# A change to a kernel

A Trainium2 kernel in raw Bass. Each change is traced through the code before it is run; then its result is given, and at the end why.

## The inputs

The reference program's inputs, by name, type and shape:

~~~text
L0_attn_x: float32 [2, 1024, 128]
L0_attn_wq: float32 [128, 128]
L0_attn_bq: float32 [128]
L0_attn_wk: float32 [128, 128]
L0_attn_bk: float32 [128]
L0_attn_wv: float32 [128, 128]
L0_attn_bv: float32 [128]
L0_attn_wo: float32 [128, 128]
L0_attn_bo: float32 [128]
L0_ffn_w1_w: float32 [512, 128]
L0_ffn_w1_s: float32 [512]
L0_ffn_w2_w: float32 [512, 128]
L0_ffn_w2_s: float32 [512]
L0_ffn_h1_w: float32 [512, 512]
L0_ffn_h1_s: float32 [512]
L0_ffn_h2_w: float32 [512, 512]
L0_ffn_h2_s: float32 [512]
L0_ffn_w3_w: float32 [128, 512]
L0_ffn_w3_s: float32 [128]
~~~

## The kernel

This version passes the check below. Parts that the changes do not touch are left out, as marked.

~~~python
from contextlib import ExitStack
import concourse.bass as bass
from concourse import mybir
ALU = mybir.AluOpType
ACT = mybir.ActivationFunctionType
AX = mybir.AxisListType
F32 = mybir.dt.float32
F32R = mybir.dt.float32r
BF16 = mybir.dt.bfloat16
P = 128
B, L, D = 2, 1024, 128
H, DH = 16, 8
HID = 512
TOK = B * L
SCALE = 1.0 / H ** 0.5
EPS = 1e-5
C = 512
NC_ = TOK // C
HG = 4
NG = H // HG
G_ALL = B * NG
QC = L // C
ARENA = 16512
SLOT_BYTES = 16384
LATE_AT = ARENA + 6 * SLOT_BYTES + TOK * 4 + 3 * D * 4
U_ALL = G_ALL * QC
KT = L // P
PARTS = 3
HALVES = 2
ROWS = DH * HALVES * HALVES
GROUP = 64
MROWS = GROUP
TROWS = MROWS - PARTS
PAIR = HG // 2
QT = C // P
TURNS = HG * QT
LEAD = 9
THALF = 10
PER = 4
STEPS = PER * KT
ITERS = U_ALL // PER
LOAD_INC = [16 * 8, 16 * 4]
STORE_INC = 16 * HALVES
MROW_INC = 32
MT = HID // P
TILES = C // P
FIRST_BANKS, LATE_BANK = [7, 0, 6, 1], 5
MAX_BANK = 2
JOB_BANKS = [0, 1, 6, 7]
HALF = C // 2
HALVES_ALL = 2 * U_ALL * KT
SCORES = U_ALL * KT * HG
TAIL = (U_ALL * TURNS - TURNS - LEAD + 1) // 2 + 1
TURN_AT = {2 * KT * (w - 1) + THALF: w for w in range(1, U_ALL)}
def heads(n):
    return ((1, 0, 3, 2), (1, 3, 0, 2))[n // HG >= TAIL][n % HG]
# ... lines 57 to 59 left out
    def place(key):
        bank = order.pop(0)
        order.append(bank)
        plan[key] = bank, last.get(bank)
        last[bank] = key
# ... lines 65 to 84 left out
PLAN = bank_plan()
WO_BANK, X1T_BANK, INEXACT_BANK = [2, 3, 6, 7], [2, 4, 6, 7], 4
GATE_BANK, GELU_BANK = 0, 4
W3_BANK, BACK_BANK = [6, 6, 0, 6, 2], [7, 7, 1, 7, 3]
SLICE = {"w1": 0, "w2": 1, "h1": 2, "h2": 2 + MT, "w3": 2 + 2 * MT}
SLICES = 3 + 2 * MT
LATE = SLICES + TOK // P * D // HID
PIECE = LATE // (ITERS - 1)
FLAGGED = 8
W_STEPS = range(0, 2 * SLICES, 2)
STAGES = [(name, 2 * b + c) for b in range(B) for name in ("gate", "h1", "h2") for c in range(2)]
SLOT = dict(zip(STAGES, (0, 1, 2, 3, 0, 1, 2, 3, 0, 1, 2, 3)))
GELUS = [s for s in STAGES if s[0] != "gate"]
RING = 4
MOVES = [(0, 0, 8), (1, 0, 6), (1, 6, 7), (1, 7, 8)]
MOVED = [16 * HG * ((u1 - u0 + QC - 1) // QC) for _, u0, u1 in MOVES]
PIECES = [(0, 0, 4), (1, 0, 4), (2, 0, 4), (3, 0, 2), (3, 2, 4)]
JOBS = [("k", 0), ("k", 1), ("q", 0), ("q", 1), ("k", 2), ("k", 3), ("q", 2), ("q", 3)]
EARLY = 4
WARM, FILL = 9, 6
def head_of(t):
    return 2 * (t % 2) + t % TURNS // (2 * QT), t % TURNS // 2 % QT
def build(nc, xT, wqT, wkT, wvT, woT, bq, bk, bv, bo, late,
          w1s, w2s, h1s, h2s, w3s, k_dram, q_dram, den_dram, out):
    with ExitStack() as ctx:
        def sb(name, shape, dt=F32):
            return ctx.enter_context(nc.sbuf_tensor(name, shape, dt))
        def sem(name):
            return ctx.enter_context(nc.semaphore(name))
        arena = [sb(f"arena{n}", [P, PARTS * MT * TOK], BF16) for n in range(2)]
        xT_sb = sb("xT_sb", [P, TOK])
        wq_sb, wk_sb, wv_sb = (sb(f"w{n}_sb", [P, D]) for n in "qkv")
        wo_sb = wq_sb
        late_sb = sb("late_sb", [P, LATE, HID])
        w_sb = late_sb[:, 0:SLICES, :]
        xres = late_sb[:, SLICES:LATE, :].rearrange("p n (a d) -> p (n a) d", d=D)
        w_high = sb("w_high", [P, SLICES, HID])
        w_low = nc.alloc_sbuf_tensor_at("w_low", [P, SLICES, HID], F32, offset=LATE_AT)
        bq_sb, bk_sb = sb("bq_sb", [P, 1]), sb("bk_sb", [P, 1])
        bv_bc, bo_bc = (sb(n, [P, D]) for n in ("bv_bc", "bo_bc"))
        s3_sb = sb("s3_sb", [P, 1])
        s_sb = {n: sb(f"{n}_sb", [P, MT]) for n in ("w1s", "w2s", "h1s", "h2s")}
        ident, ident_bf = sb("ident", [P, P]), sb("ident_bf", [P, P], BF16)
        hid = [nc.alloc_sbuf_tensor_at(f"hid{n}", [P, HALVES, MT, C], F32, offset=at)
               for n, at in enumerate((ARENA, ARENA + SLOT_BYTES, ARENA + 2 * SLOT_BYTES, ARENA + 5 * SLOT_BYTES))]
        qx = nc.alloc_sbuf_tensor_at("qx", [P, 2, QC, PAIR, C], F32R, offset=ARENA)
        kx = nc.alloc_sbuf_tensor_at("kx", [P, 2, PAIR, L], F32R, offset=ARENA + 2 * QC * PAIR * C * 4)
        low = arena[0][:, 8 * PAIR * L:].bitcast(F32).rearrange("p (n t) -> p n t", n=2)
        attn = arena[1][:, 0:2 * U_ALL * C].bitcast(F32).rearrange("p (u c) -> p u c", c=C)
        probs = arena[1][:, 2 * U_ALL * C:].bitcast(F32).rearrange("p (s h c) -> p s h c", s=2, h=HG)
        prt = sb("prt", [P, 4 * TOK], BF16)
        high = prt[:, 0:4 * TOK].bitcast(F32).rearrange("p (n t) -> p n t", n=2)
        part = {n: (high[:, a], low[:, a]) for a, n in enumerate("qk")}
        proj = late_sb[:, 0:4, :]
        den = prt[:, 0:2 * TOK].bitcast(F32)
        x1T = prt[:, 2 * TOK:4 * TOK].bitcast(F32).rearrange("p (s j t) -> p s j t", s=2, j=HALVES)
        attn_c = xT_sb
        den_c = [sb(f"den_c{n}", [P, (u1 - u0) * C * HG // P]) for n, (_, u0, u1) in enumerate(MOVES)]
        v_sb = sb("v_sb", [P, G_ALL, KT, HG * DH])
        v_pad = sb("v_pad", [P, 2, KT, HG, 32])
        gate, zT = (v_pad[:, :, :, :, :].rearrange("p s k h e -> p (s k h e)")[:, n * 2 * C:(n + 1) * 2 * C]
                    .rearrange("p (s c) -> p s c", s=2) for n in range(2))
        negmax = sb("negmax", [P, 2, TURNS])
        zeros = sb("zeros", [P, TURNS])
        mrest = sb("mrest", [P, TURNS])
# ... lines 150 to 162 left out
        ps = ctx.enter_context(nc.psum_tensor("ps", [P, 8, C], F32))
        def turned(w):
            return ps[:, PLAN["max", w][0], :].bitcast(BF16)[:, 0:P]
# ... lines 166 to 171 left out
        rows_set = sem("rows_set")
        ones_set = sem("ones_set")
        ident_ready = sem("ident_ready")
        job_done = sem("job_done")
        v_proj = sem("v_proj")
        split_high = sem("split_high")
        split_low = sem("split_low")
        proj_ready = sem("proj_ready")
        split_late = sem("split_late")
        warm_set = sem("warm_set")
        k_first, q_first = sem("k_first"), sem("q_first")
        v_ready = sem("v_ready")
        k_out = [sem(f"k_out{b}") for b in range(B)]
        q_out = [sem(f"q_out{c}") for c in range(NC_)]
        rows_in = [[sem(f"rows_in{s}{c}") for c in range(QC)] for s in range(2)]
        v_staged = sem("v_staged")
        max_scores = sem("max_scores")
        max_taken = sem("max_taken")
        msplit_step = sem("msplit_step")
        max_split = sem("max_split")
# ... lines 192 to 232 left out
        def half(t):
            return t.bitcast(F32R)
        def tile_before(stage, m):
            n = STAGES.index(stage)
            if n == 0:
                return []
            name, c = STAGES[n - 1]
            if name == "gate":
                return [(gate_ready, c * MT + m + 1)]
            return [(gelu_ready, GELUS.index((name, c)) * MT + m + 1)]
        block = ctx.enter_context(nc.Block())
        @block.sync
        def _(sp):
            xT_c = xT.rearrange("p (c t) -> c p t", c=NC_)
            sp.dma_start(xT_sb[:, 0:C], xT_c[0]).then_inc(in_x[0], 16)
            sp.dma_start(bk_sb[:], bk).then_inc(in_bk, 16)
            sp.dma_start(xT_sb[:, C:2 * C], xT_c[1]).then_inc(in_x[1], 16)
            sp.dma_start(bq_sb[:], bq).then_inc(in_bq, 16)
            sp.dma_start(wv_sb[:], wvT).then_inc(in_v, 16)
            for c in range(2, NC_):
                sp.dma_start(xT_sb[:, c * C:(c + 1) * C], xT_c[c]).then_inc(in_x[c], 16)
            sp.dma_start(bv_bc[:], bv.partition_broadcast(P)).then_inc(in_v, 16)
            def store_k(b, j, g0, g1, done):
                rows = slice(g0 * HG * DH, g1 * HG * DH)
                sp.dma_start(k_dram[b * NG + g0:b * NG + g1, :, :, j].rearrange("g h d t -> (g h d) t"),
                             part["k"][j][rows, b * L:(b + 1) * L]).then_inc(done, 16)
            def store_q(c, i, g0, g1, done):
                b, qc = c // QC, c % QC
                rows = slice(g0 * HG * DH, g1 * HG * DH)
                sp.dma_start(q_dram[i, qc, b * NG + g0:b * NG + g1].rearrange("g h d j t -> (g h d) j t"),
                             part["q"][i][rows, c * C:(c + 1) * C].unsqueeze(1)
                             .broadcast_to([(g1 - g0) * HG * DH, HALVES, C])).then_inc(done, 16)
            def load_k(g, slot):
                for r in range(2):
                    for i in range(HALVES):
                        at = r * GROUP + i * HALVES * DH
                        src = k_dram[bass.ds(g, 1), r * PAIR:(r + 1) * PAIR].rearrange("o h d j t -> (o d j) h t")
                        sp.dma_start(kx[at:at + HALVES * DH, slot].bitcast(F32), src).then_inc(rows_in[slot][0], 16)
            def load_q(g, slot, qc):
                for r in range(2):
                    for i in range(HALVES):
                        at = r * GROUP + i * HALVES * DH
                        src = q_dram[i, qc, bass.ds(g, 1), r * PAIR:(r + 1) * PAIR]\
                            .rearrange("o h d j t -> (o d j) h t")
                        sp.dma_start(qx[at:at + HALVES * DH, slot, qc].bitcast(F32), src)\
                          .then_inc(rows_in[slot][qc], 16)
            def load_rows(g, slot):
                load_k(g, slot)
                load_q(g, slot, 0)
                load_q(g, slot, 1)
            def load_max(i, w):
                slot, qc = w // QC % 2, w % QC
                sp.wait_ge(max_copied, i * PER + w + 1)
                for r in range(2):
                    sp.dma_start(qx[r * GROUP + TROWS:r * GROUP + MROWS, slot, qc].bitcast(F32)
                                 .rearrange("i h t -> i (h t)"),
                                 mT[PARTS * TURNS // 2 * r:PARTS * TURNS // 2 * (r + 1), w % 2, :])\
                      .then_inc(mrow_in[w % 2], 16)
            sp.wait_ge(split_high, 2)
            store_k(0, 0, 0, 1, k_first)
            sp.wait_ge(split_low, 2)
            store_k(0, 1, 0, 1, k_first)
            sp.wait_ge(k_first, STORE_INC)
            load_k(0, 0)
            sp.wait_ge(split_low, 4)
            sp.wait_ge(rows_in[0][0], LOAD_INC[0])
            for i in range(HALVES):
                store_q(1, i, 0, NG, q_out[1])
            sp.wait_ge(q_out[1], STORE_INC)
            load_q(0, 0, 1)
            for j in range(HALVES):
                store_k(0, j, 1, NG, k_out[0])
            for i in range(HALVES):
                store_q(0, i, 1, NG, q_out[0])
            sp.wait_ge(k_out[0], STORE_INC)
            sp.wait_ge(q_out[0], STORE_INC)
            load_rows(1, 1)
            load_max(0, 0)
            sp.wait_ge(split_late, 2)
            for j in range(HALVES):
                store_k(1, j, 0, NG, k_out[1])
            for c in range(QC):
                sp.wait_ge(split_late, 3 + c)
                for i in range(HALVES):
                    store_q(QC + c, i, 0, NG, q_out[QC + c])
            sp.dma_start(bo_bc[:], bo.partition_broadcast(P)).then_inc(in_mid, 16)
            sp.wait_ge(job_done, len(JOBS))
            sp.dma_start(wo_sb[:], woT).then_inc(in_mid, 16)
            for dst, src in ((s3_sb[:], w3s),
                             (s_sb["w1s"][:], w1s), (s_sb["w2s"][:], w2s),
                             (s_sb["h1s"][:], h1s), (s_sb["h2s"][:], h2s)):
                sp.dma_start(dst, src).then_inc(in_ffn, 16)
            sp.wait_ge(k_out[1], STORE_INC)
            for c in (2, 3):
                sp.wait_ge(q_out[c], STORE_INC)
            with sp.Fori(0, ITERS - 1) as i:
                load_max(i, 1)
# ... lines 330 to 338 left out
            def gather(n):
                b, u0, u1 = MOVES[n]
                sp.wait_ge(unit_out, b * 8 + u1 + 1)
                for j in range(HG):
                    row = attn[32 * j + DH:32 * j + DH + 1, b * 8 + u0:b * 8 + u1, :]
                    sp.dma_start(den_c[n][32 * j:32 * j + 32, :],
                                 row.rearrange("o u c -> o (u c)").rearrange("o (x y) -> o x y", x=32))\
                      .then_inc(den_in[n], 16)
            def spread(n):
                b, u0, u1 = MOVES[n]
                sp.wait_ge(den_ready, n + 1)
                g0, g1 = u0 // QC, (u1 + QC - 1) // QC
                t0, t1 = (0, L) if u1 - u0 >= QC else (u0 % QC * C, u0 % QC * C + C)
                dram = den_dram[b, :, g0:g1, t0:t1]
                sp.dma_start(dram, den_c[n][:, :]).then_inc(den_out, 16)
                sp.wait_ge(den_out, 16 * n + 16)
                for g in range(g0, g1):
                    sp.dma_start(den[g * HG * DH:(g + 1) * HG * DH, b * L + t0:b * L + t1],
                                 dram[:, g - g0].unsqueeze(1).broadcast_to([HG, DH, t1 - t0]))\
                      .then_inc(den_back[n], 16)
            def move(n):
                b, u0, u1 = MOVES[n]
                sp.wait_ge(unit_out, b * 8 + u1 + 1)
                for g in range(u0 // QC, (u1 + QC - 1) // QC):
                    q0, q1 = max(u0, g * QC), min(u1, g * QC + QC)
                    for j in range(HG):
                        sp.dma_start(attn_c[(g * HG + j) * DH:(g * HG + j + 1) * DH,
                                            b * L + (q0 - g * QC) * C:b * L + (q1 - g * QC) * C],
                                     attn[32 * j:32 * j + DH, b * 8 + q0:b * 8 + q1, :]
                                     .rearrange("d u c -> d (u c)")).then_inc(moved[n], 16)
# ... lines 369 to 384 left out
            def store(n, c, t0, t1):
                sp.wait_ge(out_ready, n + 1)
                at = bass.ds(c * TILES + t0, t1 - t0)
                sp.dma_start(out_t[:, at, :], xres[:, at, :]).then_inc(out_in, 16)
            for n, (c, t0, t1) in enumerate(PIECES):
                store(n, c, t0, t1)
            sp.wait_ge(out_in, 16 * len(PIECES))
        @block.scalar
        def _(act):
            act.dma_start(wk_sb[:], wkT).then_inc(in_k, 16)
            act.dma_start(wq_sb[:], wqT).then_inc(in_q, 16)
            def warm(func):
                nc.scalar.activation(warmed[:], zeros[:, 0:1], func)
            act.wait_ge(zeros_set, 1)
            nc.scalar.activation(warmed[:], zeros[:, 0:1], ACT.Exp).then_inc(unit_out, 1)
            def bias(name):
                return (bq_sb if name == "q" else bk_sb)[:, 0:1]
            def store_q_first(i):
                act.dma_start(q_dram[i, 0, 0:1].rearrange("g h d j t -> (g h d) j t"),
                              part["q"][i][0:HG * DH, 0:C].unsqueeze(1).broadcast_to([HG * DH, HALVES, C]))\
                   .then_inc(q_first, 16)
            act.wait_ge(in_bk, 16)
            for n, (name, c) in enumerate(JOBS[:EARLY]):
                if n == 2:
                    act.wait_ge(in_bq, 16)
                act.wait_ge(job_done, n + 1)
                nc.scalar.activation(part[name][0][:, c * C:(c + 1) * C].bitcast(F32R), ps[:, JOB_BANKS[n], :],
                                     ACT.Identity, bias=bias(name)).then_inc(split_high, 1)
                if (name, c) == ("q", 0):
                    act.wait_ge(split_high, n + 1)
                    store_q_first(0)
            act.wait_ge(split_low, 3)
            store_q_first(1)
            act.wait_ge(q_first, STORE_INC)
            for r in range(2):
                for i in range(HALVES):
                    at = r * GROUP + i * HALVES * DH
                    act.dma_start(qx[at:at + HALVES * DH, 0, 0].bitcast(F32),
                                  q_dram[i, 0, 0, r * PAIR:(r + 1) * PAIR].rearrange("h d j t -> (d j) h t"))\
                       .then_inc(rows_in[0][0], 16)
            for n, (name, c) in enumerate(JOBS[EARLY:]):
                act.wait_ge(job_done, EARLY + n + 1)
                nc.scalar.activation(proj[:, n, :], ps[:, JOB_BANKS[n], :], ACT.Identity, bias=bias(name))\
                  .then_inc(proj_ready, 1)
                act.wait_ge(proj_ready, n + 1)
                nc.scalar.activation(part[name][0][:, c * C:(c + 1) * C].bitcast(F32R), proj[:, n, :],
                                     ACT.Copy).then_inc(split_high, 1)
            def exp(n):
                act.wait_ge(scores, n + 1)
                nc.scalar.activation(probs[:, n // HG % 2, heads(n), :], ps[:, PLAN["score", n][0], :], ACT.Exp,
                                     scale=SCALE).then_inc(exp_done, 1)
            attn_flat = arena[1][:, 0:2 * U_ALL * C].bitcast(F32)
            def copy_max(w):
                act.wait_ge(max_turned, w + 1)
                nc.scalar.activation(mT[:, w % 2, :], turned(w), ACT.Copy).then_inc(max_copied, 1)
            copy_max(0)
            for h in range(-2, HALVES_ALL):
# ... lines 442 to 446 left out
                if h // 2 - STEPS * (ITERS - 1) in W_STEPS and h % 2 == 1:
                    n = W_STEPS.index(h // 2 - STEPS * (ITERS - 1))
                    if n == 0:
                        act.wait_ge(in_w, 16 * (ITERS - 1))
                    nc.scalar.activation(half(w_high[:, n, :]), w_sb[:, n, :], ACT.Copy).then_inc(w_rounded, 1)
                if h > 0 and h % (2 * KT) == 2 * KT - 1:
                    act.wait_ge(pv_done, h // 2 + 1)
                    nc.scalar.activation(attn_flat[:, h // (2 * KT) * C:(h // (2 * KT) + 1) * C],
                                         ps[:, PLAN["pv", h // (2 * KT)][0], :], ACT.Copy).then_inc(unit_out, 1)
            def silu(c, m):
                n = c * MT + m
                act.wait_ge(tile_mm, STAGES.index(("gate", c)) * MT + m + 1)
                if n >= 2:
                    act.wait_ge(gated, n - 1)
                nc.scalar.activation(gate[:, m % 2, :], ps[:, GATE_BANK + 2 * (m % 2), :], ACT.Silu,
                                     scale=s_sb["w1s"][:, m:m + 1]).then_inc(silu_done, 1)
            def round_gate(c, m):
                act.wait_ge(gated, c * MT + m + 1)
                nc.scalar.activation(half(hid[SLOT["gate", c]][:, 0, m, :]), hf[:, m % RING, :],
                                     ACT.Copy).then_inc(gate_high, 1)
            def gelu(name, c, m):
                act.wait_ge(tile_mm, STAGES.index((name, c)) * MT + m + 1)
                for done, count in tile_before((name, c), m):
                    act.wait_ge(done, count)
                bank, scale = ps[:, GELU_BANK + m % 2, :], s_sb[name + "s"][:, m:m + 1]
                nc.scalar.activation(hf[:, m % RING, :], bank, ACT.Gelu, scale=scale).then_inc(gelu_done, 1)
                nc.scalar.activation(half(hid[SLOT[name, c]][:, 0, m, :]), bank, ACT.Gelu, scale=scale)\
                  .then_inc(gelu_done, 1)
            def scale_out(n):
                c, t0, t1 = PIECES[n]
                act.wait_ge(w3_done, n + 1)
                if n >= 2:
                    act.wait_ge(w3_back, n - 1)
                nc.scalar.activation(zT[:, n % 2, 0:(t1 - t0) * P], ps[:, W3_BANK[n], 0:(t1 - t0) * P], ACT.Identity,
                                     scale=s3_sb[:, 0:1]).then_inc(w3_scaled, 1)
            def gate_chunk(c):
                for m in range(MT):
                    silu(c, m)
                    if m > 0:
                        round_gate(c, m - 1)
            def gelu_chunk(name, c):
                for m in range(MT):
                    gelu(name, c, m)
            warm(ACT.Silu)
            act.wait_ge(in_ffn, 80)
            gate_chunk(0)
            round_gate(0, MT - 1)
# ... lines 494 to 513 left out
        def _(pool):
            nc.gpsimd.memset(zeros[:], 0.0).then_inc(zeros_set, 1)
            nc.gpsimd.memset(ones[:], 1.0).then_inc(ones_set, 1)
            pool.wait_ge(ones_set, 1)
            for slot in range(2):
                for r in range(2):
                    at = slice(r * GROUP + ROWS, (r + 1) * GROUP)
                    nc.gpsimd.memset(kx[at, slot].bitcast(F32), 1.0).then_inc(ones_set, 1)
                    pool.wait_ge(ones_set, slot * 2 + r + 2)
            nc.gpsimd.memset(power[:], -0.5).then_inc(ones_set, 1)
            nc.gpsimd.memset(v_pad[:], 1.0).then_inc(ones_set, 1)
            nc.gpsimd.memset(mpart[:], 0.0).then_inc(ones_set, 1)
            pool.wait_ge(ones_set, 8)
            nc.gpsimd.memset(ident[:], 1.0).then_inc(ident_ready, 1)
            pool.wait_ge(ident_ready, 1)
            nc.gpsimd.affine_select(out=ident[:], in_=ident[:], compare_op=ALU.is_equal, fill=0.0, base=0,
                                    pattern=[[-1, P]], channel_multiplier=1).then_inc(ident_ready, 1)
            pool.wait_ge(ident_ready, 2)
            nc.gpsimd.tensor_copy(ident_bf[:], ident[:]).then_inc(ident_ready, 1)
            pool.wait_ge(ident_ready, 3)
            def stage_v(g, slot):
                nc.gpsimd.tensor_copy(
                    v_pad[:, slot, :, :, 0:DH],
                    v_sb[:, :, :, :].rearrange("p g k (h d) -> p (g k) h d", h=HG)[:, bass.ds(g * KT, KT), :, :]
                ).then_inc(v_staged, 1)
            def split_max(i, w):
                m, rest = (t.rearrange("p (r n) -> p r n", r=2) for t in (negmax[:, w % 2, :], mrest[:]))
                none = zeros[:, :].rearrange("p (r n) -> p r n", r=2)
                parts = mpart[:, w % 2, 0:PARTS * TURNS].rearrange("p (r i n) -> p i r n", r=2, i=PARTS)
                done = i * (3 * PER) + 3 * w
                pool.wait_ge(max_taken, i * (PER * TURNS) + w * TURNS + TURNS)
                nc.gpsimd.tensor_tensor(parts[:, 0], m, none, ALU.add).then_inc(msplit_step, 1)
                pool.wait_ge(msplit_step, done + 1)
                nc.gpsimd.tensor_tensor(rest, m, parts[:, 0], ALU.subtract).then_inc(msplit_step, 1)
                pool.wait_ge(msplit_step, done + 2)
                nc.gpsimd.tensor_tensor(parts[:, 1], rest, none, ALU.add).then_inc(msplit_step, 1)
                pool.wait_ge(msplit_step, done + 3)
                nc.gpsimd.tensor_tensor(parts[:, 2], rest, parts[:, 1], ALU.subtract).then_inc(max_split, 1)
            pool.wait_ge(v_ready, 2)
            stage_v(0, 0)
            stage_v(1, 1)
            for n, (name, c) in enumerate(JOBS[EARLY:]):
                at = slice(c * C, (c + 1) * C)
                pool.wait_ge(split_high, EARLY + n + 1)
                nc.gpsimd.tensor_tensor(part[name][1][:, at], proj[:, n, :], part[name][0][:, at],
                                        ALU.subtract).then_inc(split_late, 1)
            split_max(0, 0)
            pool.wait_ge(v_ready, NC_)
            def left_w(n):
                pool.wait_ge(w_rounded, n + 1)
                nc.gpsimd.tensor_tensor(half(w_low[:, n, :]), w_sb[:, n, :], w_high[:, n, :],
                                        ALU.subtract).then_inc(w_left, 1)
            with pool.Fori(0, ITERS - 1) as i:
                split_max(i, 1)
                split_max(i, 2)
                pool.wait_ge(pv_done, i * STEPS + STEPS // 2)
                stage_v(i * 2 + 2, 0)
                split_max(i, 3)
                split_max(i, 4)
                pool.wait_ge(pv_done, i * STEPS + STEPS)
                stage_v(i * 2 + 3, 1)
            def rstds(n, slot, k):
                pool.wait_ge(var_ready, n + 1)
                nc.gpsimd.tensor_scalar(veps[:, slot, 0:k], mv[:, slot, 0:k, 1], EPS, None, ALU.add)\
                  .then_inc(pow_step, 1)
                pool.wait_ge(pow_step, n + 1)
                nc.gpsimd.tensor_tensor(rstd[:, slot, 0:k], veps[:, slot, 0:k], power[:, 0:k], ALU.pow)\
                  .then_inc(rstd_ready, 1)
            def left_gate(c):
                dst = hid[SLOT["gate", c]]
                for m in range(MT):
                    pool.wait_ge(gate_high, c * MT + m + 1)
                    nc.gpsimd.tensor_tensor(half(dst[:, 1, m, :]), hf[:, m % RING, :], dst[:, 0, m, :],
                                            ALU.subtract).then_inc(gate_ready, 1)
            for k in range(STEPS):
# ... lines 589 to 592 left out
                if k == KT:
                    pool.wait_ge(in_mid, 32)
                    nc.gpsimd.tensor_tensor(xres[:], xres[:],
                                            bo_bc[:, :].unsqueeze(1).broadcast_to([P, TOK // P, D]),
# ... lines 597 to 610 left out
        def _(dve):
            def split(n):
                name, c = JOBS[n]
                at = slice(c * C, (c + 1) * C)
                dve.wait_ge(split_high, n + 1)
                nc.vector.scalar_tensor_tensor(
                    out=part[name][1][:, at].bitcast(F32R), in0=ps[:, JOB_BANKS[n % 4], :],
                    scalar=(bq_sb if name == "q" else bk_sb)[:, 0:1], in1=part[name][0][:, at],
                    op0=ALU.add, op1=ALU.subtract).then_inc(split_low, 1)
            def no_rows(slot):
                for r in range(2):
                    at = slice(r * GROUP + ROWS, (r + 1) * GROUP)
                    nc.vector.memset(qx[at, slot].bitcast(F32), 0.0).then_inc(rows_set, 1)
            nc.vector.memset(hf[:, 0, 0:C // 2], 0.0).then_inc(warm_set, 1)
            no_rows(0)
            dve.wait_ge(in_bk, 16)
            dve.wait_ge(in_bq, 16)
            for n in range(EARLY):
                split(n)
            dve.wait_ge(in_v, 32)
            for c in range(NC_):
                dve.wait_ge(v_proj, c + 1)
                b, k0 = c // (NC_ // B), (c % (NC_ // B)) * TILES
                nc.vector.tensor_tensor(
                    v_sb[:, b * NG:(b + 1) * NG, k0:k0 + TILES, :],
                    ps[:, MAX_BANK + c, :].rearrange("p (t g e) -> p g t e", t=TILES, g=NG),
                    bv_bc[:, :].rearrange("p (g e) -> p g e", g=NG).unsqueeze(2)
                    .broadcast_to([P, NG, TILES, HG * DH]),
                    ALU.add).then_inc(v_ready, 1)
            no_rows(1)
            def turn(i, t):
                dve.wait_ge(max_scores, i * (PER * TURNS) + t + 1)
                if t % TURNS == 0 and t >= 2 * TURNS:
                    dve.wait_ge(max_split, i * PER + t // TURNS - 1)
                bank = MAX_BANK + 2 * (t % 2)
                h, q = head_of(t)
                nc.vector.tensor_reduce(negmax[:, t // TURNS % 2, h * QT + q:h * QT + q + 1],
                                        ps[:, bank:bank + 2, :], AX.XY, ALU.max, negate=True)\
                  .then_inc(max_taken, 1)
            for t in range(TURNS + LEAD):
# ... lines 651 to 655 left out
            def invert(n):
                dve.wait_ge(den_in[n], 64)
                nc.vector.reciprocal(den_c[n][:], den_c[n][:]).then_inc(den_ready, 1)
            def norm(c):
                if c == 0:
                    dve.wait_ge(den_back[0], 16 * NG)
                    dve.wait_ge(moved[0], MOVED[0])
                if c == QC:
                    dve.wait_ge(den_back[1], 16 * (NG - 1))
                    dve.wait_ge(moved[1], MOVED[1])
                if c >= QC:
# ... lines 667 to 671 left out
            def flag(n0, n1):
                dve.wait_ge(w_left, n1)
                nc.vector.tensor_scalar(nonzero[:, 0:n1 - n0, :], w_low[:, n0:n1, :], 0.0, None,
                                        ALU.not_equal).then_inc(flagged, 1)
# ... lines 676 to 688 left out
            def normalize(n, slot, dst):
                dve.wait_ge(rstd_ready, n + 1)
                for t in range(dst.shape[1]):
                    ins = nc.vector.tensor_scalar(dst[:, t, :], z[:, slot, t, :], mv[:, slot, t, 0:1],
                                                  rstd[:, slot, t:t + 1], ALU.subtract, ALU.mult)
                return ins
            def first_stats(c):
                dve.wait_ge(wo_done, c + 1)
                if c == 0:
                    dve.wait_ge(xres_ready, 1)
                statistics(c, c % 2, ps[:, WO_BANK[c], :], xres[:, c * TILES:(c + 1) * TILES, :])
            def first_apply(c):
                if c == 0:
                    dve.wait_ge(v_staged, G_ALL)
                normalize(c, c % 2, x1[:, c * TILES:(c + 1) * TILES, :]).then_inc(x1_ready, 1)
            def split_x1(c):
                bank = ps[:, X1T_BANK[c], :]
                dve.wait_ge(x1_turned, c + 1)
                if c >= 2:
                    dve.wait_ge(tile_mm, (STAGES.index(("gate", c - 2)) + 1) * MT)
                nc.vector.tensor_copy(half(x1T[:, c % 2, 0, :]), bank).then_inc(x1_split, 1)
                dve.wait_ge(x1_split, 2 * c + 1)
                nc.vector.tensor_tensor(half(x1T[:, c % 2, 1, :]), bank, x1T[:, c % 2, 0, :], ALU.subtract)\
                  .then_inc(x1_split, 1)
            def gate_tile(c, m):
                n = c * MT + m
                dve.wait_ge(silu_done, n + 1)
                for done, count in tile_before(("gate", c), m):
                    dve.wait_ge(done, count)
                nc.vector.scalar_tensor_tensor(
                    out=hf[:, m % RING, :], in0=ps[:, GATE_BANK + 2 * (m % 2) + 1, :],
                    scalar=s_sb["w2s"][:, m:m + 1], in1=gate[:, m % 2, :],
                    op0=ALU.mult, op1=ALU.mult).then_inc(gated, 1)
            def left_gelu(name, c, m):
                n, dst = GELUS.index((name, c)) * MT + m, hid[SLOT[name, c]]
                dve.wait_ge(gelu_done, 2 * n + 2)
                nc.vector.tensor_tensor(half(dst[:, 1, m, :]), hf[:, m % RING, :], dst[:, 0, m, :],
                                        ALU.subtract).then_inc(gelu_ready, 1)
# ... lines 727 to 778 left out
            def last_stats(n):
                c, t0, t1 = PIECES[n]
                dve.wait_ge(w3_back, n + 1)
                statistics(n + NC_, n % 2, ps[:, BACK_BANK[n], 0:(t1 - t0) * P],
                           x1[:, c * TILES + t0:c * TILES + t1, :])
            def last_apply(n):
                c, t0, t1 = PIECES[n]
                normalize(n + NC_, n % 2, xres[:, c * TILES + t0:c * TILES + t1, :]).then_inc(out_ready, 1)
# ... lines 787 to 808 left out
        def _(pe):
            def busy(n, bank, cols=C):
                for _ in range(n):
                    nc.tensor.matmul(ps[:, bank, 0:cols], nonzero[:, 0, 0:P], nonzero[:, 0, 0:cols],
                                     start=True, stop=True)
            def job(n):
                name, c = JOBS[n]
                pe.wait_ge(in_x[c], 16)
                if n >= EARLY:
                    pe.wait_ge(split_low, n - EARLY + 1)
                nc.tensor.matmul(ps[:, JOB_BANKS[n % 4], :], (wq_sb if name == "q" else wk_sb)[:],
                                 xT_sb[:, c * C:(c + 1) * C], start=True, stop=True).then_inc(job_done, 1)
# ... lines 821 to 826 left out
            job(2)
            job(3)
            pe.wait_ge(in_v, 32)
            for c in range(NC_):
                pe.wait_ge(in_x[c], 16)
                for t in range(TILES):
                    ins = nc.tensor.matmul(ps[:, MAX_BANK + c, t * P:(t + 1) * P],
                                           xT_sb[:, c * C + t * P:c * C + (t + 1) * P], wv_sb[:],
                                           start=True, stop=True)
                ins.then_inc(v_proj, 1)
            for n in range(EARLY, len(JOBS)):
                job(n)
            pe.wait_ge(proj_ready, 1)
            busy(FILL, FIRST_BANKS[1])
            def turn(t, part):
                slot, qc, (h, q) = t // (QC * TURNS) % 2, t // TURNS % QC, head_of(t)
                at, h = slice(h // PAIR * GROUP, h // PAIR * GROUP + TROWS), h % PAIR
                if part == 0:
                    if t >= 2:
                        pe.wait_ge(max_taken, t - 1)
                    if t % TURNS == 0:
                        pe.wait_ge(rows_in[slot][qc], (t // (PER * TURNS) + 1) * LOAD_INC[qc])
                ins = nc.tensor.matmul(ps[:, MAX_BANK + 2 * (t % 2) + part, :],
                                       qx[at, slot, qc, h, q * P:(q + 1) * P],
                                       kx[at, slot, h, part * C:(part + 1) * C], start=True, stop=True)
                if part == 1:
                    ins.then_inc(max_scores, 1)
            def bank_free(prior):
                if prior is None:
                    return
                kind, n = prior
                if kind == "max":
                    pe.wait_ge(max_copied, n + 1)
                elif kind == "score":
                    pe.wait_ge(exp_done, n + 1)
                elif kind == "unit":
                    pe.wait_ge(unit_out, n + 2)
                else:
                    pe.wait_ge(max_taken, n)
            def turn_max(w):
                pe.wait_ge(max_split, w + 1)
                bank_free(PLAN["max", w][1])
                nc.tensor.transpose(turned(w), mpart[:, w % 2, :], ident_bf[:])\
                  .then_inc(max_turned, 1)
            def score(n):
                w, kt, h = n // (KT * HG), n // HG % KT, heads(n)
                slot, qc = w // QC % 2, w % QC
                bank, prior = PLAN["score", n]
                bank_free(prior)
                if n % (KT * HG) == 0:
                    pe.wait_ge(mrow_in[w % 2], (w // 2 + 1) * MROW_INC)
                at = slice(h // PAIR * GROUP, h // PAIR * GROUP + MROWS)
                nc.tensor.matmul(ps[:, bank, :], kx[at, slot, h % PAIR, kt * P:(kt + 1) * P],
                                 qx[at, slot, qc, h % PAIR, :], start=True, stop=True)\
                  .then_inc(scores, 1)
            def product(h):
                w, kt, part = h // (2 * KT), h // 2 % KT, h % 2
                if part == 0:
                    if kt == 0 and w % QC == 0:
                        pe.wait_ge(v_staged, w // QC + 1)
                    pe.wait_ge(exp_done, h // 2 * HG + HG)
                    if kt == 0:
                        bank_free(PLAN["pv", w][1])
                at = slice(part * HALF, (part + 1) * HALF)
                for n in range(HG):
                    ins = nc.tensor.matmul(ps[32 * n:32 * n + 32, PLAN["pv", w][0], at], v_pad[:, w // QC % 2, kt, n, :],
                                           probs[:, h // 2 % 2, n, at], start=(kt == 0 and part == 0),
                                           stop=(kt == KT - 1 and part == 1),
                                           tile_position=(0, 32 * n))
                if part == 1:
                    ins.then_inc(pv_done, 1)
            pe.wait_ge(v_ready, NC_)
            pe.wait_ge(rows_set, 2)
            pe.wait_ge(ones_set, 3)
            for t in range(TURNS + LEAD - 2):
                turn(t, 0)
                turn(t, 1)
                busy(1, FIRST_BANKS[1])
                busy(1, FIRST_BANKS[1], C // 2)
                if t == TURNS + 2:
                    pe.wait_ge(ident_ready, 3)
                    pe.wait_ge(proj_ready, EARLY)
                    turn_max(0)
            pe.wait_ge(rows_set, 4)
            pe.wait_ge(ones_set, 5)
            def out_proj(c):
                pe.wait_ge(chunk_normed, c + 1)
                if c == 0:
                    pe.wait_ge(in_mid, 32)
                    pe.wait_ge(max_taken, U_ALL * TURNS)
                if c == 2:
                    pe.wait_ge(unit_out, U_ALL + 1)
                for t in range(TILES):
                    at = slice(c * C + t * P, c * C + (t + 1) * P)
                    ins = nc.tensor.matmul(ps[:, WO_BANK[c], t * P:(t + 1) * P], attn_c[:, at], wo_sb[:],
                                           start=True, stop=True)
                ins.then_inc(wo_done, 1)
            def turn_x1(c):
                pe.wait_ge(x1_ready, c + 1)
                if X1T_BANK[c] == INEXACT_BANK:
                    pe.wait_ge(inexact_set, 1)
                for t in range(TILES):
                    ins = nc.tensor.transpose(ps[:, X1T_BANK[c], t * P:(t + 1) * P],
                                              x1[:, c * TILES + t, :], ident[:])
                ins.then_inc(x1_turned, 1)
            def count(n0, n1):
                pe.wait_ge(flagged, 1 if n0 == 0 else 2)
                for n in range(n0, n1):
                    ins = nc.tensor.matmul(ps[0:1, INEXACT_BANK, :], ones[:], nonzero[:, n - n0, :],
                                           start=(n == 0), stop=(n == SLICES - 1))
                ins.then_inc(counted, 1)
            BEHIND = {STEPS - 11: (out_proj, 0), STEPS - 10: (out_proj, 1),
# ... lines 939 to 957 left out
                def product(n, a, j, k, start, stop):
                    stationary, moving = operands(n, a, j, k)
                    return nc.tensor.matmul(dsts[n], half(stationary), half(moving), start=start, stop=stop)
# ... lines 961 to 973 left out
            def weight(a, n, cols):
                return (w_high, w_low)[a][:, n, cols]
            def gate_tile(c, m):
                n = c * MT + m
                if m == 0:
                    pe.wait_ge(x1_split, 2 * c + 2)
                if n >= 2:
                    pe.wait_ge(gated, n - 1)
                cols, bank = slice(m * P, (m + 1) * P), GATE_BANK + 2 * (m % 2)
                product_sums([ps[:, bank, :], ps[:, bank + 1, :]], 1,
                             lambda n, a, j, k: (weight(a, SLICE[("w1", "w2")[n]], cols), x1T[:, c % 2, j, :]))\
                    .then_inc(tile_mm, 1)
            def gelu_tile(name, c, m):
# ... lines 987 to 991 left out
                def operands(_, a, j, k):
                    if m == 0 and a == 0 and j == 0:
                        if name == "h1":
                            pe.wait_ge(gate_ready, c * MT + k + 1)
                        else:
                            pe.wait_ge(gelu_ready, GELUS.index(before) * MT + k + 1)
                    return weight(a, SLICE[name] + k, cols), src[:, j, k, :]
                product_sums([ps[:, GELU_BANK + m % 2, :]], MT, operands).then_inc(tile_mm, 1)
            def w3_products(n):
                c, t0, t1 = PIECES[n]
                src, at = hid[SLOT["h2", c]], slice(t0 * P, t1 * P)
                if n == 0:
                    pe.wait_ge(x1_split, 2 * NC_)
                if n in (1, 3):
                    pe.wait_ge(w3_scaled, 1 if n == 1 else 2)
                def operands(_, a, j, k):
                    if t0 == 0 and a == 0 and j == 0:
                        pe.wait_ge(gelu_ready, GELUS.index(("h2", c)) * MT + k + 1)
                    return weight(a, SLICE["w3"], slice(k * D, (k + 1) * D)), src[:, j, k, at]
                product_sums([ps[:, W3_BANK[n], 0:(t1 - t0) * P]], MT, operands).then_inc(w3_done, 1)
            def w3_turn_back(n):
                c, t0, t1 = PIECES[n]
                pe.wait_ge(w3_scaled, n + 1)
                if n in (1, 3):
                    pe.wait_ge(z_ready, NC_ + (1 if n == 1 else 2))
                for t in range(t1 - t0):
                    at = slice(t * P, (t + 1) * P)
                    ins = nc.tensor.transpose(ps[:, BACK_BANK[n], at], zT[:, n % 2, at], ident[:])
                ins.then_inc(w3_back, 1)
            AFTER = {("h1", 0, 1): (out_proj, 2), ("h1", 1, 1): (out_proj, 3),
# ... lines 1022 to 1040 left out
def kernel(L0_attn_x, L0_attn_wq, L0_attn_bq, L0_attn_wk, L0_attn_bk, L0_attn_wv, L0_attn_bv,
# ... lines 1042 to 1046 left out
    def columns(v, n):
        return np.ascontiguousarray(np.asarray(v).reshape(n, -1).T)
    def turned(w):
        return np.ascontiguousarray(np.asarray(w).T)
    def rows(a):
        return a.reshape(-1, P, a.shape[1]).transpose(1, 0, 2).reshape(P, -1)
# ... lines 1053 to 1067 left out
    args = {n: nc.dram_tensor(f"in_{n}", a.shape, F32, kind="ExternalInput").ap() for n, a in arrays.items()}
    k_dram = nc.dram_tensor("parts_k", (G_ALL, HG, DH, HALVES, L), F32, kind="Internal").ap()
    q_dram = nc.dram_tensor("parts_q", (HALVES, QC, G_ALL, HG, DH, HALVES, C), F32, kind="Internal").ap()
    den_dram = nc.dram_tensor("den", (B, HG, NG, L), F32, kind="Internal").ap()
    out = nc.dram_tensor("out", (TOK, D), F32, kind="ExternalOutput").ap()
# ... lines 1073 to 1076 left out
~~~

## The check

Each version is built for the chip and then run in the instruction-level simulator with its race detector on. The run must end, and the outputs must be finite and agree with the reference within bounds. A version can fail by a data race, a semaphore race, a deadlock, NaN or inf, wrong values, a read of memory that it has not written, or a refusal by the build. The simulator fills memory that was never written with NaN and refuses most reads of bytes that still belong to an earlier tile.

## Change 1, to the kernel above

~~~diff
--- before.py
+++ after.py
@@ -22,7 +22,7 @@
 QC = L // C
 ARENA = 16512
 SLOT_BYTES = 16384
-LATE_AT = ARENA + 6 * SLOT_BYTES + TOK * 4 + 3 * D * 4
+LATE_AT = ARENA + 7 * SLOT_BYTES + TOK * 4 + 3 * D * 4
 U_ALL = G_ALL * QC
 KT = L // P
 PARTS = 3
@@ -101,8 +101,12 @@
 PIECES = [(0, 0, 4), (1, 0, 4), (2, 0, 4), (3, 0, 2), (3, 2, 4)]
 JOBS = [("k", 0), ("k", 1), ("q", 0), ("q", 1), ("k", 2), ("k", 3), ("q", 2), ("q", 3)]
 EARLY = 4
+FIRST_HEADS = (0, 2, 1, 3)
 WARM, FILL = 9, 6
+LATE_JOBS = (1, 4, 7, 10)
 def head_of(t):
+    if t < TURNS:
+        return FIRST_HEADS[t // QT], t % QT
     return 2 * (t % 2) + t % TURNS // (2 * QT), t % TURNS // 2 % QT
 def build(nc, xT, wqT, wkT, wvT, woT, bq, bk, bv, bo, late,
           w1s, w2s, h1s, h2s, w3s, k_dram, q_dram, den_dram, out):
@@ -111,7 +115,9 @@
             return ctx.enter_context(nc.sbuf_tensor(name, shape, dt))
         def sem(name):
             return ctx.enter_context(nc.semaphore(name))
-        arena = [sb(f"arena{n}", [P, PARTS * MT * TOK], BF16) for n in range(2)]
+        arena0 = sb("arena0", [P, PARTS * MT * TOK], BF16)
+        prt = sb("prt", [P, 4 * TOK], BF16)
+        arena = [arena0, sb("arena1", [P, PARTS * MT * TOK], BF16)]
         xT_sb = sb("xT_sb", [P, TOK])
         wq_sb, wk_sb, wv_sb = (sb(f"w{n}_sb", [P, D]) for n in "qkv")
         wo_sb = wq_sb
@@ -126,13 +132,13 @@
         s_sb = {n: sb(f"{n}_sb", [P, MT]) for n in ("w1s", "w2s", "h1s", "h2s")}
         ident, ident_bf = sb("ident", [P, P]), sb("ident_bf", [P, P], BF16)
         hid = [nc.alloc_sbuf_tensor_at(f"hid{n}", [P, HALVES, MT, C], F32, offset=at)
-               for n, at in enumerate((ARENA, ARENA + SLOT_BYTES, ARENA + 2 * SLOT_BYTES, ARENA + 5 * SLOT_BYTES))]
+               for n, at in enumerate((ARENA, ARENA + SLOT_BYTES, ARENA + 2 * SLOT_BYTES, ARENA + 6 * SLOT_BYTES))]
         qx = nc.alloc_sbuf_tensor_at("qx", [P, 2, QC, PAIR, C], F32R, offset=ARENA)
         kx = nc.alloc_sbuf_tensor_at("kx", [P, 2, PAIR, L], F32R, offset=ARENA + 2 * QC * PAIR * C * 4)
         low = arena[0][:, 8 * PAIR * L:].bitcast(F32).rearrange("p (n t) -> p n t", n=2)
         attn = arena[1][:, 0:2 * U_ALL * C].bitcast(F32).rearrange("p (u c) -> p u c", c=C)
         probs = arena[1][:, 2 * U_ALL * C:].bitcast(F32).rearrange("p (s h c) -> p s h c", s=2, h=HG)
-        prt = sb("prt", [P, 4 * TOK], BF16)
+        parts = nc.alloc_sbuf_tensor_at("parts", [P, HALVES, 2, TOK], F32, offset=ARENA + 2 * SLOT_BYTES)
         high = prt[:, 0:4 * TOK].bitcast(F32).rearrange("p (n t) -> p n t", n=2)
         part = {n: (high[:, a], low[:, a]) for a, n in enumerate("qk")}
         proj = late_sb[:, 0:4, :]
@@ -179,7 +185,8 @@
         proj_ready = sem("proj_ready")
         split_late = sem("split_late")
         warm_set = sem("warm_set")
-        k_first, q_first = sem("k_first"), sem("q_first")
+        head_in = [sem(f"head_in{h}") for h in range(HG)]
+        rows_set_late = sem("rows_set_late")
         v_ready = sem("v_ready")
         k_out = [sem(f"k_out{b}") for b in range(B)]
         q_out = [sem(f"q_out{c}") for c in range(NC_)]
@@ -240,6 +247,10 @@
             if name == "gate":
                 return [(gate_ready, c * MT + m + 1)]
             return [(gelu_ready, GELUS.index((name, c)) * MT + m + 1)]
+        def spread_q(eng, h, j, qc, done):
+            at = h // PAIR * GROUP + j * HALVES * DH
+            eng.dma_start(qx[at:at + HALVES * DH, 0, qc, h % PAIR, :].bitcast(F32),
+                          parts[h * DH:(h + 1) * DH, :, 0, qc * C:(qc + 1) * C]).then_inc(done, 16)
         block = ctx.enter_context(nc.Block())
         @block.sync
         def _(sp):
@@ -288,24 +299,27 @@
                                  .rearrange("i h t -> i (h t)"),
                                  mT[PARTS * TURNS // 2 * r:PARTS * TURNS // 2 * (r + 1), w % 2, :])\
                       .then_inc(mrow_in[w % 2], 16)
-            sp.wait_ge(split_high, 2)
-            store_k(0, 0, 0, 1, k_first)
+            def spread_k(h, j):
+                at = h // PAIR * GROUP + j * HALVES * DH
+                sp.dma_start(kx[at:at + HALVES * DH, 0, h % PAIR, :].bitcast(F32),
+                             parts[h * DH:(h + 1) * DH, j, 1, 0:L].unsqueeze(1).broadcast_to([DH, HALVES, L]))\
+                  .then_inc(head_in[h], 16)
             sp.wait_ge(split_low, 2)
-            store_k(0, 1, 0, 1, k_first)
-            sp.wait_ge(k_first, STORE_INC)
-            load_k(0, 0)
+            for h in FIRST_HEADS:
+                for j in range(HALVES):
+                    spread_k(h, j)
             sp.wait_ge(split_low, 4)
-            sp.wait_ge(rows_in[0][0], LOAD_INC[0])
-            for i in range(HALVES):
-                store_q(1, i, 0, NG, q_out[1])
-            sp.wait_ge(q_out[1], STORE_INC)
-            load_q(0, 0, 1)
+            for h in range(HG):
+                for j in range(HALVES):
+                    spread_q(sp, h, j, 1, rows_in[0][1])
             for j in range(HALVES):
                 store_k(0, j, 1, NG, k_out[0])
-            for i in range(HALVES):
-                store_q(0, i, 1, NG, q_out[0])
+            for c in range(QC):
+                for i in range(HALVES):
+                    store_q(c, i, 1, NG, q_out[c])
             sp.wait_ge(k_out[0], STORE_INC)
-            sp.wait_ge(q_out[0], STORE_INC)
+            for c in range(QC):
+                sp.wait_ge(q_out[c], STORE_INC)
             load_rows(1, 1)
             load_max(0, 0)
             sp.wait_ge(split_late, 2)
@@ -399,10 +413,6 @@
             nc.scalar.activation(warmed[:], zeros[:, 0:1], ACT.Exp).then_inc(unit_out, 1)
             def bias(name):
                 return (bq_sb if name == "q" else bk_sb)[:, 0:1]
-            def store_q_first(i):
-                act.dma_start(q_dram[i, 0, 0:1].rearrange("g h d j t -> (g h d) j t"),
-                              part["q"][i][0:HG * DH, 0:C].unsqueeze(1).broadcast_to([HG * DH, HALVES, C]))\
-                   .then_inc(q_first, 16)
             act.wait_ge(in_bk, 16)
             for n, (name, c) in enumerate(JOBS[:EARLY]):
                 if n == 2:
@@ -411,17 +421,13 @@
                 nc.scalar.activation(part[name][0][:, c * C:(c + 1) * C].bitcast(F32R), ps[:, JOB_BANKS[n], :],
                                      ACT.Identity, bias=bias(name)).then_inc(split_high, 1)
                 if (name, c) == ("q", 0):
-                    act.wait_ge(split_high, n + 1)
-                    store_q_first(0)
-            act.wait_ge(split_low, 3)
-            store_q_first(1)
-            act.wait_ge(q_first, STORE_INC)
-            for r in range(2):
-                for i in range(HALVES):
-                    at = r * GROUP + i * HALVES * DH
-                    act.dma_start(qx[at:at + HALVES * DH, 0, 0].bitcast(F32),
-                                  q_dram[i, 0, 0, r * PAIR:(r + 1) * PAIR].rearrange("h d j t -> (d j) h t"))\
-                       .then_inc(rows_in[0][0], 16)
+                    act.wait_ge(split_low, n + 1)
+                    for h in FIRST_HEADS[:PAIR]:
+                        for j in range(HALVES):
+                            spread_q(act, h, j, 0, head_in[h])
+            for h in FIRST_HEADS[PAIR:]:
+                for j in range(HALVES):
+                    spread_q(act, h, j, 0, head_in[h])
             for n, (name, c) in enumerate(JOBS[EARLY:]):
                 act.wait_ge(job_done, EARLY + n + 1)
                 nc.scalar.activation(proj[:, n, :], ps[:, JOB_BANKS[n], :], ACT.Identity, bias=bias(name))\
@@ -552,6 +558,9 @@
             pool.wait_ge(v_ready, 2)
             stage_v(0, 0)
             stage_v(1, 1)
+            for r in range(2):
+                at = slice(r * GROUP + ROWS, (r + 1) * GROUP)
+                nc.gpsimd.memset(qx[at, 1].bitcast(F32), 0.0).then_inc(rows_set_late, 1)
             for n, (name, c) in enumerate(JOBS[EARLY:]):
                 at = slice(c * C, (c + 1) * C)
                 pool.wait_ge(split_high, EARLY + n + 1)
@@ -625,7 +634,7 @@
             no_rows(0)
             dve.wait_ge(in_bk, 16)
             dve.wait_ge(in_bq, 16)
-            for n in range(EARLY):
+            for n in range(EARLY - 1):
                 split(n)
             dve.wait_ge(in_v, 32)
             for c in range(NC_):
@@ -637,7 +646,7 @@
                     bv_bc[:, :].rearrange("p (g e) -> p g e", g=NG).unsqueeze(2)
                     .broadcast_to([P, NG, TILES, HG * DH]),
                     ALU.add).then_inc(v_ready, 1)
-            no_rows(1)
+            split(EARLY - 1)
             def turn(i, t):
                 dve.wait_ge(max_scores, i * (PER * TURNS) + t + 1)
                 if t % TURNS == 0 and t >= 2 * TURNS:
@@ -834,17 +843,19 @@
                                            xT_sb[:, c * C + t * P:c * C + (t + 1) * P], wv_sb[:],
                                            start=True, stop=True)
                 ins.then_inc(v_proj, 1)
-            for n in range(EARLY, len(JOBS)):
-                job(n)
-            pe.wait_ge(proj_ready, 1)
-            busy(FILL, FIRST_BANKS[1])
+            pe.wait_ge(split_low, EARLY)
+            busy(FILL, JOB_BANKS[-1])
             def turn(t, part):
                 slot, qc, (h, q) = t // (QC * TURNS) % 2, t // TURNS % QC, head_of(t)
                 at, h = slice(h // PAIR * GROUP, h // PAIR * GROUP + TROWS), h % PAIR
                 if part == 0:
                     if t >= 2:
                         pe.wait_ge(max_taken, t - 1)
-                    if t % TURNS == 0:
+                    if t < TURNS and t % QT == 0:
+                        pe.wait_ge(head_in[FIRST_HEADS[t // QT]], 64)
+                    elif t % (PER * TURNS) == 0:
+                        pe.wait_ge(rows_in[slot][qc], t // (PER * TURNS) * LOAD_INC[qc])
+                    elif t % TURNS == 0:
                         pe.wait_ge(rows_in[slot][qc], (t // (PER * TURNS) + 1) * LOAD_INC[qc])
                 ins = nc.tensor.matmul(ps[:, MAX_BANK + 2 * (t % 2) + part, :],
                                        qx[at, slot, qc, h, q * P:(q + 1) * P],
@@ -901,13 +912,19 @@
             for t in range(TURNS + LEAD - 2):
                 turn(t, 0)
                 turn(t, 1)
-                busy(1, FIRST_BANKS[1])
-                busy(1, FIRST_BANKS[1], C // 2)
+                if t in LATE_JOBS:
+                    job(EARLY + LATE_JOBS.index(t))
+                elif t - 1 not in LATE_JOBS:
+                    if t > LATE_JOBS[-1]:
+                        pe.wait_ge(proj_ready, 1)
+                    bank = JOB_BANKS[0 if t > LATE_JOBS[-1] else -1]
+                    busy(1, bank)
+                    busy(1, bank, C // 2)
                 if t == TURNS + 2:
                     pe.wait_ge(ident_ready, 3)
                     pe.wait_ge(proj_ready, EARLY)
                     turn_max(0)
-            pe.wait_ge(rows_set, 4)
+            pe.wait_ge(rows_set_late, 2)
             pe.wait_ge(ones_set, 5)
             def out_proj(c):
                 pe.wait_ge(chunk_normed, c + 1)
~~~

### Trace

1. The diff, in order.
   - `LATE_AT` moves by one `SLOT_BYTES`. `FIRST_HEADS` and `LATE_JOBS` are added, and `head_of` changes for t < 16.
   - `prt` is allocated between arena0 and arena1, `hid3` moves to slot 6, and a new alias `parts` appears.
   - `k_first` and `q_first` are removed; `head_in[4]` and `rows_set_late` are added.
   - `spread_q` and `spread_k` copy SBUF to SBUF in place of the DRAM round trip for group 0. The stores for groups 1 and up are reshaped.
   - ACT issues `spread_q` for qc 0. Pool clears the slot 1 rows of `qx`. DVE delays `split(3)`.
   - PE drops the early jobs 4..7 and issues them inside the turns; the waits in `turn` and the fill banks change.

2. Layout. An arena is 3*4*2048*2 = 49152 bytes, three slots. `prt` is 4*2048*2 = 16384 bytes, slot 3, so arena1 covers slots 4..6. `probs` starts 32768 bytes into arena1, at slot 6, where `hid3` now lies. xT takes 8192 bytes and the three weights 1536, so `late_sb` begins at ARENA + 7 slots + 9728, which equals the new `LATE_AT`. `low` begins 32768 bytes into arena0 (slot 2), and `high` is slot 3. `parts` takes 2*2*2048*4 = 32768 bytes from slot 2, so `parts[:,0]` is `low` and `parts[:,1]` is `high`. In the third index, 0 is q and 1 is k. The addresses agree.

3. Does the new row order still form every product? `spread_k` puts k half j at row 16j+2d+dup. `spread_q` puts q half i at row 16j+2d+i. Rows 0..31 therefore hold each (i, j, d) once. The half order is reversed from the DRAM version, but `kx` and `qx` agree, so the sum over terms is complete. The equal-count shapes [16,512] and [8,2,512] are a plain reshaping, as `gather` also does between [32,y] and [1,32,y].

4. Who writes `parts` before the reads? SP waits `split_low` 2. Each `split(n)` first waits `split_high` n+1, so both halves of k0 and k1 are in place. ACT waits `split_low` 3 for q0. SP waits `split_low` 4 for q1. Nothing overlaps in columns 0:1024, since Pool's late subtraction writes columns 1024 and up.

5. Could the delayed `split(3)` deadlock? DVE runs splits 0..2, then four v additions, then split 3. PE issues jobs 2 and 3 and the v matmuls before `pe.wait_ge(split_low, EARLY)`. ACT waits only for `split_low` 3 before producing `split_high` 4. The chain advances.

6. First unit. Each `head_in[h]` receives two k DMAs and two q DMAs, 4*16 = 64. PE waits 64 at t = 0, 4, 8, 12 for heads 0, 2, 1, 3. That is the full total, so it proves every copy landed. `head_of(t)` gives PE and DVE the same head and q for t < 16, and the column `h * QT + q` follows.

7. PSUM banks of the late jobs. Jobs 4, 5, 6, 7 at t = 1, 4, 7, 10 use banks 0, 1, 6, 7 and wait `split_low` 1..4, after both readers of each bank. Fill goes to bank 7 until t = 9, after `split_low` 4. From t = 12 it goes to bank 0 after `proj_ready` 1, the read of job 4. `bank_plan` is partly left out; bank 0 is also what `FIRST_BANKS[1]` gave.

8. Slot 1 rows. Pool's memset of `qx[32:64, 1]` and `[96:128, 1]` raises `rows_set_late` to 2, and PE waits for 2 after t = 22. `load_rows(1, 1)` writes rows 0..31 and 64..95, which are disjoint. The maximum rows of slot 1 come from unit 2, whose transpose PE issues after that wait. Ordered.

9. Stores. k_out[0] gets two DMAs, 32. q_out[0] and q_out[1] get two each, 32, and all are waited for. Group 0 of batch 0 is no longer in DRAM; the printed loads from there at this stage are for group 1.

10. Second unit, qc 1. Is the count for `rows_in[0][1]` still right? The old `load_q` issued r × i = 4 DMAs, 64, which equals `LOAD_INC[1] = 16 * 4`. The new code is `for h in range(HG): for j in range(HALVES): spread_q(sp, h, j, 1, rows_in[0][1])`, 8 DMAs and 128. `LOAD_INC` is unchanged.

11. PE at t = 16: slot = 16 // 32 % 2 = 0 and qc = 1. `t < TURNS` is false and 16 % 64 is not 0, so the last branch runs: `pe.wait_ge(rows_in[0][1], (0 + 1) * 64)`. Eight DMAs are in flight on a semaphore that ends at 128. Does any order make 64 mean the first four? The Trainium skill's DMA page says completion is not FIFO per issuing engine, and that two in-flight DMAs sharing one semaphore can fill each other's count. Any mixture of increments can meet 64. Turn 16 reads head 0 and turn 17 head 2, whose copies are issued fifth and sixth.

12. Does something else order PE behind all eight? The `head_in` waits cover only `kx` and the qc 0 copies. SP waits k_out and q_out afterwards, but before turn 16 PE waits for nothing that SP issues behind those waits. `turn_max(0)` comes at t = 18. No printed line waits for 128 before turn 16.

13. A later trip: t = 80 (slot 0, qc 1) computes (80 // 64 + 1) * 64 = 128, already reached by the second unit's copies. The next `load_q` into slot 0, qc 1 then has no wait of its own. By contrast, the [0][0] path was adjusted: at t = 64 it waits 1 * 128, because its first load now counts on `head_in`. The surplus of 64 on [0][1] persists.

14. Weighing. Layout, row order, banks, first unit and slot 1 rows close. The open fault is certain in structure: a wait for 64 on a semaphore with eight unordered increments summing to 128. It is met first at turn 16, as an ambiguous wait; the unordered `qx` reads follow from it, so a data race report is the nearest alternative. Forecast: the detector reports a semaphore race on `rows_in[0][1]`.

Verdict before the run: it fails with a semaphore race (chance of passing: 4 in 100).

### Result

The version read memory that it had not written, or went out of bounds.

~~~text
RuntimeError: Attempt to read data for sbuf tensor parts_56 (id: 33) accessed memory that's potentially conflicting with
  - arena0 (line 115, 
~~~

## Trying a fix

The message, cut after `arena0 (line 115,`, refuses a read through `parts`. `spread_k` and `spread_q` read slots 2 and 3 under that name, but `part` writes the low halves through `arena[0]` and the high halves through `prt`. The addresses agree; the bytes still belong to the tensors that wrote them. The printed aliases `kx`, `qx` and `hid` are written and read under one name. The added `parts` line sets this off. A repair can give `low` and `high` the owner that the copies read; making them views of `parts` covers every writer and store, while one DMA over both halves stays possible. Steps 10 to 13 also hold: eight copies bring `rows_in[0][1]` to 128 while turn 16 waits for 64, so that wait needs one more `LOAD_INC[1]` on every trip.

~~~diff
--- before.py
+++ after.py
@@ -136,9 +136,9 @@
         qx = nc.alloc_sbuf_tensor_at("qx", [P, 2, QC, PAIR, C], F32R, offset=ARENA)
         kx = nc.alloc_sbuf_tensor_at("kx", [P, 2, PAIR, L], F32R, offset=ARENA + 2 * QC * PAIR * C * 4)
-        low = arena[0][:, 8 * PAIR * L:].bitcast(F32).rearrange("p (n t) -> p n t", n=2)
+        parts = nc.alloc_sbuf_tensor_at("parts", [P, HALVES, 2, TOK], F32, offset=ARENA + 2 * SLOT_BYTES)
+        low = parts[:, 0, :, :]
         attn = arena[1][:, 0:2 * U_ALL * C].bitcast(F32).rearrange("p (u c) -> p u c", c=C)
         probs = arena[1][:, 2 * U_ALL * C:].bitcast(F32).rearrange("p (s h c) -> p s h c", s=2, h=HG)
-        parts = nc.alloc_sbuf_tensor_at("parts", [P, HALVES, 2, TOK], F32, offset=ARENA + 2 * SLOT_BYTES)
-        high = prt[:, 0:4 * TOK].bitcast(F32).rearrange("p (n t) -> p n t", n=2)
+        high = parts[:, 1, :, :]
         part = {n: (high[:, a], low[:, a]) for a, n in enumerate("qk")}
         proj = late_sb[:, 0:4, :]
@@ -857,5 +857,6 @@
                         pe.wait_ge(rows_in[slot][qc], t // (PER * TURNS) * LOAD_INC[qc])
                     elif t % TURNS == 0:
-                        pe.wait_ge(rows_in[slot][qc], (t // (PER * TURNS) + 1) * LOAD_INC[qc])
+                        extra = 1 if t // TURNS % PER == 1 else 0
+                        pe.wait_ge(rows_in[slot][qc], (t // (PER * TURNS) + 1 + extra) * LOAD_INC[qc])
                 ins = nc.tensor.matmul(ps[:, MAX_BANK + 2 * (t % 2) + part, :],
                                        qx[at, slot, qc, h, q * P:(q + 1) * P],
~~~

Projection halves are now written and read through `parts`, so the copies find bytes that belong to their own name. Turn 16 waits for 128 and turn 80 for 192, the full totals, while the slot 1 waits are unchanged. `den`, `x1T` and `hid` later overwrite these bytes under other names, but read back only what they wrote. The risks are a left-out line that reaches the halves through `arena[0]` or `prt`, and another fault hidden behind the early stop. Chance of passing: 77 in 100.

The patched version failed with a data race.

~~~text
RaceCondition: Serialization hazard (Pool instruction with Q7 core 2 writing SBUF partitions 32-47 then Pool instruction with Q7 core 0 writing SBUF partitions 32-47): the earlier instruction is Pool instruction #19 and engine Pool is only synchronized with Pool instructions through #17 when the current instruction issues; two Q7 cores both reading, or both writing, the same 16 SBUF partitions at the same time can corrupt data and hang the Pool engine (seen on trn2 hardware). Make the Pool engine wait for the earlier instruction's completion before it issues the current one.
Earlier instruction:
I-1777 :  PL TensorCopy out=[dt.float32@v_pad_set+1024:[[2048, 128], [32, 32], [1, 8]]] in=[dt.float32@v_sb_set+256:[[2048, 128], [1, 256]]]  update:S[v_staged]++1
Current instruction:
[cut]
~~~

### A second try, on top of the first

The run shows that the first fault is gone: reads through `parts` now pass, and a fault that the early stop hid shows. Instruction #19 is a 128-partition v copy by `stage_v`, in which core 2 writes partitions 32-47. The current instruction is cut; the added `nc.gpsimd.memset(qx[at, 1]...)` fits it, since cores count from the start partition, so a start at 32 gives 32-47 to core 0. Pool is synchronized only through #17, before either copy. Waiting for `v_staged` 2 before the loop orders both. The same slip lies behind the memsets: the late subtraction spans all partitions from core 0 and follows without a wait on them, as its own waits cover ACT. Waiting for `rows_set_late` after each memset, as the `kx` memsets do with `ones_set`, closes it.

~~~diff
--- before.py
+++ after.py
@@ -559,7 +559,9 @@
             stage_v(0, 0)
             stage_v(1, 1)
+            pool.wait_ge(v_staged, 2)
             for r in range(2):
                 at = slice(r * GROUP + ROWS, (r + 1) * GROUP)
                 nc.gpsimd.memset(qx[at, 1].bitcast(F32), 0.0).then_inc(rows_set_late, 1)
+                pool.wait_ge(rows_set_late, r + 1)
             for n, (name, c) in enumerate(JOBS[EARLY:]):
                 at = slice(c * C, (c + 1) * C)
~~~

Pool now issues each memset only after both v copies are complete, and issues the late subtraction only after both memsets. The counts are exact: two copies raise `v_staged` to 2, and the memsets raise `rows_set_late` to 1 and 2, with nothing else raising it. Each wait concerns an earlier Pool instruction, so no cycle of engines can arise. What remains is a fault further on, in bank use or in left-out lines, which neither run has reached. Chance of passing: 80 in 100.

The patched version passed the check.

The pass confirms that both reported faults are gone; no run tested the `extra` wait alone, and the patched version was not run on a chip. The ownership edit changes no address or order, so for the first fault only the check becomes quiet and the program does the same. The Pool waits cure the core overlap, giving up an overlap of the v copies with the memsets. The wait for `rows_set_late` 1 adds more order than needed: the two memsets share no partition, and the wait for 2 covers both.

## Why change 1 failed

The check refuses most reads of bytes that another tensor wrote, the copies' reads through `parts` among them. The old stores read the very views that had been written. By the code's arithmetic a chip would read the right bytes, and `split_low` orders them (not run).

The second rule, from the Trainium skill's GPSIMD page: Pool instructions in a row are no barrier between cores; a wait is. Before the change DVE cleared these rows, so no Pool core was involved.

The trace in hindsight. Step 4 went wrong: it matched writers by address, after step 2 had closed on "The addresses agree". Neither asked under which tensor the bytes were written, although no printed line has `parts` as an output. That read comes at `split_low` 2, long before turn 16, so the ranking in step 14 was wrong too.

Step 8 closed on "Ordered" after it had looked at PE and the DMAs. It did not set the moved memset beside the Pool copies in front of it and the subtraction behind it, whose cores divide the partitions from another start. Step 14 then wrongly counted the slot 1 rows among the points that close.

The count in steps 10 to 13 stands, and the Trainium skill's DMA page, on semaphores shared by DMAs in flight, makes it harmful on a chip as well. Neither failed run shows anything of it. The patched version does not have it: `extra` makes the waits 128 at t = 16 and 192 at t = 80.

To carry over. When a change adds a fixed-offset alias over existing buffers, check for each read that the bytes were last written through that same tensor; equal addresses and a correct wait do not satisfy this checker. When it moves an instruction to Pool at another start partition, check which core serves each partition in the Pool instructions before and after it.
